# PSUM layout of the projection prologue (transposed x and h groups) in a raw-semaphore GNN + residual + LayerNorm kernel

A Trainium2 kernel in raw Bass, reviewed for correctness before it was run.

## The reference

~~~python
import numpy as np
import jax
import jax.numpy as jnp
def _softmax(x, axis=-1):
    return jax.nn.softmax(x, axis=axis)
def _gelu(x):
    return jax.nn.gelu(x, approximate=True)
def _silu(x):
    return jax.nn.silu(x)
def _sigmoid(x):
    return jax.nn.sigmoid(x)
def _layernorm(x, axis=-1, eps=1e-05):
    m = jnp.mean(x, axis=axis, keepdims=True)
    v = jnp.var(x, axis=axis, keepdims=True)
    return (x - m) / jnp.sqrt(v + eps)
def _scatter_add(tgt, idx, src, axis=0):
    return tgt.at[idx].add(src)
def _segment_sum(src, seg, n):
    return jax.ops.segment_sum(src, seg, n)
kernel_name = 'mk_adj_resnorm_d1_adj_r2_2981d6'
def setup_inputs(seed: int=0):
    np.random.seed(seed)
    _w = jnp.asarray
    def _rec_inputs():
        import jax
        import jax.numpy as jnp
        _gk = jax.random.key(seed)
        x = -0.000929 + 1 * jax.random.normal(jax.random.fold_in(_gk, 1), (8192, 64), jnp.float32)
        _w = (1.0 + jnp.arange(8192, dtype=jnp.float32)) ** (-0.5)
        _w = _w / _w.mean()
        _pij = jnp.clip(0.00195312 * _w[:, None] * _w[None, :], 0.0, 1.0)
        _a = jax.random.uniform(jax.random.fold_in(_gk, 2), (8192, 8192)) < _pij
        _a = jnp.logical_or(_a, jnp.eye(8192, dtype=bool))
        _af = _a.astype(jnp.float32)
        _af = _af * jax.random.uniform(jax.random.fold_in(_gk, 3), (8192, 8192), jnp.float32, 0.05, 1)
        adj = _af
        return (x, adj)
    x, adj = _rec_inputs()
    def _L0_gnn_setup():
        import jax, jax.numpy as jnp
        import numpy as np
        N = 8192
        F_IN = 64
        F_OUT = 64
        key = jax.random.key(seed)
        k1, k2, k3 = jax.random.split(key, 3)
        inp = jax.random.normal(k1, (N, F_IN), dtype=jnp.float32)
        adj = jax.random.uniform(k2, (N, N), dtype=jnp.float32)
        limit = np.sqrt(6.0 / (F_IN + F_OUT)).astype(np.float32)
        W = jax.random.uniform(k3, (F_IN, F_OUT), dtype=jnp.float32, minval=-limit, maxval=limit)
        b = jnp.zeros((F_OUT,), dtype=jnp.float32)
        return {'input': inp, 'adj': adj, 'W': W, 'b': b}
    _L0_gnn_all = _L0_gnn_setup()
    _L0_gnn_in = {k: v for k, v in _L0_gnn_all.items() if k in ('W', 'b')}
    del _L0_gnn_all
    return {'x': x, 'adj': adj, 'L0_gnn_W': _L0_gnn_in['W'], 'L0_gnn_b': _L0_gnn_in['b']}
def reference(x, adj, L0_gnn_W, L0_gnn_b):
    import jax
    import jax.numpy as jnp
    def _L0_gnn_ref(input, adj, W, b):
        import jax, jax.numpy as jnp
        import numpy as np
        N = 8192
        F_IN = 64
        F_OUT = 64
        h = input @ W
        out = adj @ h + b
        return out
    x = _layernorm(x + _L0_gnn_ref(x, adj, L0_gnn_W, L0_gnn_b), axis=-1)
    return x
_drawn_inputs = setup_inputs
def setup_inputs(seed=0):
    import zlib
    import numpy as np
    out = dict(_drawn_inputs(seed))
    spreads = {'L0_gnn_b': (0.0, 0.1)}
    factors = {}
    for name, (base, spread) in spreads.items():
        noise = np.random.default_rng([zlib.crc32(name.encode()), seed]).standard_normal(out[name].shape)
        drawn = base * np.exp(spread * noise) if base else spread * noise
        out[name] = jnp.asarray(drawn.astype(out[name].dtype))
    for name, factor in factors.items():
        out[name] = (out[name] * factor).astype(out[name].dtype)
    return out
~~~

## The kernel before

This version failed with a data race:

~~~text
PsumBankConflict: PSUM bank conflict (core 0): Activation READ(h_ps0) and the earlier PE WRITE(h_ps0) both use PSUM bank 5, partitions 0-31, and nothing orders them: the earlier instruction is PE instruction #27 and engine Activation is only synchronized with PE instructions through #16. Two engines may not access one 2048-byte PSUM bank within the same 32-partition quadrant at the same time, reads included and whether or not their bytes overlap (here partitions 0-127 on PE and 0-127 on Activation): the bank is one single-ported RAM per partition and the hardware does not arbitrate. On trn2 the NEFF runs to completion and NRT reports TRAINIUM_NC_ERROR_TYPE_PSUM_COLLISION (NRT_EXEC_COMPLETED_WITH_ERR, code 1004), a colliding read can return corrupted data and a colliding Activation or DVE write is mostly dropped; measured for every pairing of a PE write, an Activation read or write and a DVE read or write in one block, clean across quadrants and across banks. Order the two with a semaphore wait, or put them on different banks. (neuron-cc's scheduler fences such pairs, in a pass concourse does not run; Tile serializes the accesses to each PSUM bank.)
Prior Instruction I-742 :  PE Matmult out=[dt.float32@h_ps0_set+448:[[512, 128], [1, 64]]] in=[dt.float32@w2_set:[[64, 64], [1, 64]], dt.float32@x_t_set+896:[[1024, 64], [1, 128]]] start_tensor_calc=True stop_tensor_calc=True tile_size=(64, 128) tile_position=(0, 0) 
[cut]
~~~

~~~python
import concourse.bass as bass
from concourse import mybir
from contextlib import ExitStack
def gnn_residual_layernorm(nc: bass.Bass, x: bass.AP, adj: bass.AP, w: bass.AP, bias: bass.AP, out: bass.AP):
    fp32 = mybir.dt.float32
    ALU = mybir.AluOpType
    ACT = mybir.ActivationFunctionType
    P = 128
    SQ = 32
    NQ = P // SQ
    N, F = x.shape
    QUAD = N // NQ
    CHUNKS = QUAD // SQ
    ROWS = 512
    BLOCKS = N // ROWS
    SUB = ROWS // SQ
    TILES = ROWS // P
    WIDTH = 256
    PIECES = QUAD // WIDTH
    CPP = WIDTH // SQ
    CPT = CPP // 2
    RAW = 4
    TRN = 4
    PAIRS = CHUNKS // 2
    GROUP = 4
    GROUPS = PAIRS // GROUP
    EPS = 1e-5
    assert PIECES % RAW == 0 and PIECES % TRN == 0 and CHUNKS * F * 4 == CPP * ROWS * 4
    ctx = ExitStack()
    with ctx:
        def sb(name, shape):
            return ctx.enter_context(nc.sbuf_tensor(name, shape, fp32))
        def pb(name, shape):
            return ctx.enter_context(nc.psum_tensor(name, shape, fp32))
        def sem(name):
            return ctx.enter_context(nc.semaphore(name))
        raw = sb("raw", [P, RAW, SUB, WIDTH])
        trn = sb("trn", [P, TRN, CPP, SUB, SQ])
        h = sb("h", [P, CHUNKS, F])
        x_chunks = trn[:, TRN - 1, :, :, :].rearrange("p c s q -> p (c s q)")
        x_rows = sb("x_rows", [P, BLOCKS, TILES * F])
        x_t = sb("x_t", [P, 2, GROUP * P])
        w2 = sb("w2", [P, F])
        bias_all = sb("bias_all", [P, TILES, F])
        ident = sb("ident", [P, P])
        fold = sb("fold", [P, F])
        sum_t = sb("sum_t", [P, 2, ROWS])
        y = sb("y", [P, 2, TILES, F])
        centred = sb("centred", [P, 2, TILES, F])
        normed = sb("normed", [P, 2, TILES, F])
        stats = sb("stats", [P, 2, TILES, 6])
        moments = sb("moments", [P, 2, TILES, 2])
        var_eps = sb("var_eps", [P, 2, TILES])
        rstd = sb("rstd", [P, 2, TILES])
        minus_half = sb("minus_half", [P, TILES])
        eps = sb("eps", [P, TILES])
        acc = [pb(f"acc{i}", [P, ROWS]) for i in range(2)]
        rows_ps = pb("rows_ps", [P, TILES, F])
        xt_ps = [pb(f"xt_ps{i}", [P, GROUP * P]) for i in range(2)]
        h_ps = [pb(f"h_ps{i}", [P, 2, GROUP * F]) for i in range(2)]
        x_landed = sem("x_landed")
        w_landed = sem("w_landed")
        bias_landed = sem("bias_landed")
        rows_landed = sem("rows_landed")
        piece_landed = [sem(f"piece_landed{i}") for i in range(RAW)]
        consts_zeroed = sem("consts_zeroed")
        consts_ready = sem("consts_ready")
        bias_added = sem("bias_added")
        x_transposed = sem("x_transposed")
        x_t_ready = sem("x_t_ready")
        h_done = sem("h_done")
        h_ready = sem("h_ready")
        half_ready = sem("half_ready")
        piece_used = sem("piece_used")
        sum_ready = sem("sum_ready")
        rows_ready = sem("rows_ready")
        y_ready = sem("y_ready")
        moments_ready = sem("moments_ready")
        var_eps_ready = sem("var_eps_ready")
        rstd_ready = sem("rstd_ready")
        centred_ready = sem("centred_ready")
        normed_ready = sem("normed_ready")
        stored = [sem(f"stored{i}") for i in range(2)]
        adj_v = adj.rearrange("(b s q) (a k w) -> b a k q s w", s=SUB, q=SQ, a=NQ, k=PIECES)
        x_v = x.rearrange("(a c r) k -> a r c k", a=NQ, r=SQ)
        x_rows_v = x.rearrange("(b p t) k -> p b (t k)", b=BLOCKS, t=TILES)
        out_v = out.rearrange("(b p t) k -> b p t k", b=BLOCKS, t=TILES)
        block = ctx.enter_context(nc.Block())
        def over_blocks(engine, body):
            for parity in range(2):
                body(parity, parity, True)
            with nc.Fori(1, BLOCKS // 2, 1, engines=[engine]) as i:
                for parity in range(2):
                    body(i * 2 + parity, parity, False)
        def load_quadrants(eng, b, k, first, quadrants):
            if not (first and k < RAW):
                eng.wait_ge(half_ready, (b * PIECES + k - RAW + 1) * 2)
            for a in quadrants:
                eng.dma_start(raw[a * SQ:(a + 1) * SQ, k % RAW, :, :], adj_v[b, a, k]).then_inc(
                    piece_landed[k % RAW], 16)
        @block.sync
        def _(sp):
            for a in range(NQ):
                sp.dma_start(x_chunks[a * SQ:(a + 1) * SQ, :].rearrange("p (c k) -> p c k", k=F),
                             x_v[a]).then_inc(x_landed, 16)
            def body(b, parity, peeled):
                first = peeled and parity == 0
                for k in range(PIECES):
                    load_quadrants(sp, b, k, first, (0, 1))
            over_blocks(mybir.EngineType.SP, body)
        @block.scalar
        def _(act):
            def keep_h(g):
                act.wait_ge(h_done, g + 1)
                for e in range(2):
                    last = nc.scalar.copy(
                        h[:, :, :].rearrange("p (g n e) f -> p g e n f", e=2, n=GROUP)[:, g, e],
                        h_ps[e][:, g % 2, :].rearrange("p (n f) -> p n f", f=F))
                last.then_inc(h_ready, 1)
            act.dma_start(w2[0:F, :], w).then_inc(w_landed, 16)
            act.dma_start(w2[F:2 * F, :], w).then_inc(w_landed, 16)
            for k in range(RAW):
                load_quadrants(act, 0, k, True, (2, 3))
            for g in range(GROUPS):
                act.wait_ge(x_transposed, g + 1)
                if g >= 2:
                    act.wait_ge(h_done, g - 1)
                nc.scalar.copy(x_t[:, g % 2, :], xt_ps[g % 2][:, :]).then_inc(x_t_ready, 1)
                if g >= 1:
                    keep_h(g - 1)
            keep_h(GROUPS - 1)
            def body(b, parity, peeled):
                first = peeled and parity == 0
                for k in range(PIECES):
                    if not (first and k < RAW):
                        load_quadrants(act, b, k, first, (2, 3))
                    if k == 6 and not first:
                        evacuate(b - 1, 1 - parity)
            def evacuate(b, parity):
                act.wait_ge(piece_used, (b + 1) * PIECES)
                nc.scalar.copy(sum_t[:, parity, :], acc[parity][:, :]).then_inc(sum_ready, 1)
            over_blocks(mybir.EngineType.Activation, body)
            evacuate(BLOCKS - 1, 1)
        @block.tensor
        def _(pe):
            pe.wait_ge(consts_ready, 1)
            pe.wait_ge(x_landed, 16 * NQ)
            pe.wait_ge(w_landed, 32)
            def h_group(g):
                pe.wait_ge(x_t_ready, g + 1)
                if g >= 2:
                    pe.wait_ge(h_ready, g - 1)
                for n in range(GROUP):
                    for e in range(2):
                        last = nc.tensor.matmul(h_ps[e][:, g % 2, n * F:(n + 1) * F],
                                                x_t[e * F:(e + 1) * F, g % 2, n * P:(n + 1) * P],
                                                w2[e * F:(e + 1) * F, :], start=True, stop=True)
                last.then_inc(h_done, 1)
            for g in range(GROUPS):
                if g >= 2:
                    pe.wait_ge(x_t_ready, g - 1)
                for n in range(GROUP):
                    at = (g * GROUP + n) * 2 * F
                    last = nc.tensor.transpose(xt_ps[g % 2][:, n * P:(n + 1) * P],
                                               x_chunks[:, at:at + 2 * F], ident[:, :])
                last.then_inc(x_transposed, 1)
                if g >= 1:
                    h_group(g - 1)
            h_group(GROUPS - 1)
            def body(b, parity, peeled):
                first = peeled and parity == 0
                for k in range(PIECES):
                    if first:
                        pe.wait_ge(h_ready, GROUPS)
                    if k == 0 and not peeled:
                        pe.wait_ge(sum_ready, b - 1)
                    for half in range(2):
                        pe.wait_ge(half_ready, (b * PIECES + k) * 2 + half + 1)
                        for c in range(CPT):
                            cc = half * CPT + c
                            chunk = k * CPP + cc
                            e = chunk % 2
                            last = nc.tensor.matmul(
                                acc[parity][e * F:(e + 1) * F, :], h[:, chunk, :],
                                trn[:, k % TRN, cc, :, :].rearrange("p s q -> p (s q)"),
                                start=(chunk < 2), stop=(chunk >= CHUNKS - 2))
                    last.then_inc(piece_used, 1)
                    if k == 3 and not first:
                        to_rows(b - 1, 1 - parity, peeled)
            def to_rows(b, parity, zeroth):
                pe.wait_ge(sum_ready, b + 1)
                if not zeroth:
                    pe.wait_ge(y_ready, b)
                for t in range(TILES):
                    last = nc.tensor.matmul(rows_ps[:, t, :],
                                            sum_t[:, parity, :].rearrange("m (p t) -> m t p", t=TILES)[:, t, :],
                                            fold[:, :], start=True, stop=True)
                last.then_inc(rows_ready, 1)
            over_blocks(mybir.EngineType.PE, body)
            to_rows(BLOCKS - 1, 1, False)
        @block.vector
        def _(dve):
            def add_rows(b, parity):
                dve.wait_ge(rows_ready, b + 1)
                nc.vector.tensor_tensor(y[:, parity, :, :].rearrange("p t f -> p (t f)"),
                                        rows_ps[:, :, :].rearrange("p t f -> p (t f)"),
                                        x_rows[:, b, :], ALU.add).then_inc(y_ready, 1)
            def row_stats(b, parity):
                dve.wait_ge(y_ready, b + 1)
                for t in range(TILES):
                    nc.vector.bn_stats(stats[:, parity, t, :], y[:, parity, t, :])
            def row_moments(b, parity):
                dve.drain()
                for t in range(TILES):
                    last = nc.vector.bn_aggr(moments[:, parity, t, :], stats[:, parity, t, :])
                last.then_inc(moments_ready, 1)
            def body(b, parity, peeled):
                first = peeled and parity == 0
                for k in range(PIECES):
                    if first and k < RAW:
                        dve.wait_ge(piece_landed[k % RAW], 16 * NQ)
                    else:
                        dve.wait_ge(piece_landed[k % RAW], (b * (PIECES // RAW) + k // RAW + 1) * 16 * NQ)
                    if first and k == TRN - 1:
                        dve.wait_ge(x_transposed, GROUPS)
                    if not (first and k < TRN):
                        dve.wait_ge(piece_used, b * PIECES + k - TRN + 1)
                    for half in range(2):
                        c = half * CPT
                        nc.vector.transpose(
                            trn[:, k % TRN, c:c + CPT, :, :],
                            raw[:, k % RAW, :, c * SQ:(c + CPT) * SQ].rearrange("p s (c r) -> p c s r", r=SQ),
                        ).then_inc(half_ready, 1)
                    if not first:
                        if k == 4:
                            if peeled:
                                dve.wait_ge(bias_added, 1)
                            add_rows(b - 1, 1 - parity)
                        elif k == 5:
                            row_stats(b - 1, 1 - parity)
                        elif k == 6:
                            row_moments(b - 1, 1 - parity)
            over_blocks(mybir.EngineType.DVE, body)
            add_rows(BLOCKS - 1, 1)
            row_stats(BLOCKS - 1, 1)
            row_moments(BLOCKS - 1, 1)
        @block.gpsimd
        def _(pool):
            pool.memset(ident[:, :], 0.0).then_inc(consts_zeroed, 1)
            pool.memset(fold[:, :], 0.0).then_inc(consts_zeroed, 1)
            pool.memset(minus_half[:, :], -0.5).then_inc(consts_zeroed, 1)
            pool.memset(eps[:, :], EPS).then_inc(consts_zeroed, 1)
            pool.wait_ge(consts_zeroed, 4)
            pool.affine_select(out=ident[:, :], in_=ident[:, :], compare_op=ALU.not_equal, fill=1.0,
                               base=0, pattern=[[-1, P]], channel_multiplier=1).then_inc(consts_zeroed, 1)
            pool.affine_select(out=fold[:, :], in_=fold[:, :], compare_op=ALU.not_equal, fill=1.0,
                               base=0, pattern=[[-1, F]], channel_multiplier=1).then_inc(consts_zeroed, 1)
            pool.wait_ge(consts_zeroed, 6)
            pool.affine_select(out=fold[:, :], in_=fold[:, :], compare_op=ALU.not_equal, fill=1.0,
                               base=-F, pattern=[[-1, F]], channel_multiplier=1).then_inc(consts_ready, 1)
            pool.dma_start(bias_all[:, :, :], bias.rearrange("(a b f) -> a b f", a=1, b=1).to_broadcast([P, TILES, F])
                           ).then_inc(bias_landed, 16)
            pool.dma_start(x_rows[:, :, :], x_rows_v).then_inc(rows_landed, 16)
            pool.wait_ge(bias_landed, 16)
            pool.wait_ge(rows_landed, 16)
            for b in range(BLOCKS):
                last = pool.tensor_tensor(x_rows[:, b, :], x_rows[:, b, :],
                                          bias_all[:, :, :].rearrange("p t f -> p (t f)"), ALU.add)
            last.then_inc(bias_added, 1)
            def normalise(b, parity, first):
                pool.wait_ge(moments_ready, b + 1)
                pool.tensor_tensor(var_eps[:, parity, :], moments[:, parity, :, 1], eps[:, :],
                                   ALU.add).then_inc(var_eps_ready, 1)
                pool.wait_ge(var_eps_ready, b + 1)
                pool.tensor_tensor(rstd[:, parity, :], var_eps[:, parity, :], minus_half[:, :],
                                   ALU.pow).then_inc(rstd_ready, 1)
                pool.wait_ge(rstd_ready, b + 1)
                if not first:
                    pool.wait_ge(stored[parity], (b // 2) * 16)
                pool.tensor_tensor(centred[:, parity, :, :], y[:, parity, :, :],
                                   moments[:, parity, :, 0:1].to_broadcast([P, TILES, F]),
                                   ALU.subtract).then_inc(centred_ready, 1)
                pool.wait_ge(centred_ready, b + 1)
                pool.tensor_tensor(normed[:, parity, :, :], centred[:, parity, :, :],
                                   rstd[:, parity, :].rearrange("p (t a) -> p t a", a=1).to_broadcast([P, TILES, F]),
                                   ALU.mult).then_inc(normed_ready, 1)
                pool.wait_ge(normed_ready, b + 1)
                pool.dma_start(out_v[b], normed[:, parity, :, :]).then_inc(stored[parity], 16)
            normalise(0, 0, True)
            normalise(1, 1, True)
            with nc.Fori(1, BLOCKS // 2, 1, engines=[mybir.EngineType.Pool]) as i:
                for parity in range(2):
                    normalise(i * 2 + parity, parity, False)
            for parity in range(2):
                pool.wait_ge(stored[parity], BLOCKS // 2 * 16)
_INS = ['x', 'adj', 'L0_gnn_W', 'L0_gnn_b']
_OUTS = [((8192, 64), 'float32')]
def kernel(**inputs):
    import numpy as _np
    import concourse.bacc as _bacc
    from concourse import mybir as _mybir
    from concourse.bass_utils import run_bass_kernel_spmd as _run
    nc = _bacc.Bacc("TRN2", target_bir_lowering=False, num_devices=1)
    arrays, args = {}, []
    for name in _INS:
        a = _np.ascontiguousarray(inputs[name])
        arrays[f"in_{name}_dram"] = a
        args.append(nc.dram_tensor(f"in_{name}_dram", a.shape, _mybir.dt.from_np(a.dtype), kind="ExternalInput").ap())
    for i, (shape, dtype) in enumerate(_OUTS):
        dt = _mybir.dt.from_np(_np.dtype(dtype))
        args.append(nc.dram_tensor(f"out_{i}_dram", shape, dt, kind="ExternalOutput").ap())
    gnn_residual_layernorm(nc, *args)
    r = _run(nc, [arrays], core_ids=[0])
    return r.results[0]["out_0_dram"]
~~~

## The change

The kernel computes `layernorm(x + adj @ (x @ W) + b)` on five engines synchronised by hand-placed semaphores. It projects x into `h` in a pipelined prologue, then streams `adj` in 512-row blocks through VectorE transposes and TensorE accumulation. The change gives each of the two in-flight h groups its own pair of PSUM tensors, so ScalarE can drain one group while TensorE fills the other. To stay within eight banks, the prologue's transposes borrow the two accumulator tensors, which are idle until the main loop.

~~~diff
--- before.py
+++ after.py
@@ -55,10 +55,10 @@
         minus_half = sb("minus_half", [P, TILES])
         eps = sb("eps", [P, TILES])
         acc = [pb(f"acc{i}", [P, ROWS]) for i in range(2)]
         rows_ps = pb("rows_ps", [P, TILES, F])
-        xt_ps = [pb(f"xt_ps{i}", [P, GROUP * P]) for i in range(2)]
-        h_ps = [pb(f"h_ps{i}", [P, 2, GROUP * F]) for i in range(2)]
+        xt_ps = acc
+        h_ps = [[pb(f"h_ps{g}{e}", [P, GROUP * F]) for e in range(2)] for g in range(2)]
         x_landed = sem("x_landed")
         w_landed = sem("w_landed")
         bias_landed = sem("bias_landed")
         rows_landed = sem("rows_landed")
@@ -114,9 +114,9 @@
                 act.wait_ge(h_done, g + 1)
                 for e in range(2):
                     last = nc.scalar.copy(
                         h[:, :, :].rearrange("p (g n e) f -> p g e n f", e=2, n=GROUP)[:, g, e],
-                        h_ps[e][:, g % 2, :].rearrange("p (n f) -> p n f", f=F))
+                        h_ps[g % 2][e][:, :].rearrange("p (n f) -> p n f", f=F))
                 last.then_inc(h_ready, 1)
             act.dma_start(w2[0:F, :], w).then_inc(w_landed, 16)
             act.dma_start(w2[F:2 * F, :], w).then_inc(w_landed, 16)
             for k in range(RAW):
@@ -151,9 +151,9 @@
                 if g >= 2:
                     pe.wait_ge(h_ready, g - 1)
                 for n in range(GROUP):
                     for e in range(2):
-                        last = nc.tensor.matmul(h_ps[e][:, g % 2, n * F:(n + 1) * F],
+                        last = nc.tensor.matmul(h_ps[g % 2][e][:, n * F:(n + 1) * F],
                                                 x_t[e * F:(e + 1) * F, g % 2, n * P:(n + 1) * P],
                                                 w2[e * F:(e + 1) * F, :], start=True, stop=True)
                 last.then_inc(h_done, 1)
             for g in range(GROUPS):
~~~

## The check

The check is the build for the chip, then a run in the instruction-level simulator with its race detector on. The run must end, and the outputs must be finite and agree with the reference within bounds. The ways it can end:

A. it passes
B. a data race: two accesses to the same memory (SBUF, PSUM or DRAM) that nothing orders, a PSUM bank conflict among them
C. a semaphore race: a wait that different increments can meet, or an increment or clear that is not ordered with a wait and can change what the wait sees
D. deadlock or hang: instructions wait on each other for ever, whether the build finds the cycle, the simulator stops, or the run times out
E. NaN or inf turns up in an output or on the way
F. wrong values: finite, but they differ from the reference by more than the check allows
G. a read of memory that was never written or still holds another tile's data, or an access out of bounds
H. the build refuses the kernel: no space, an operand or instruction that the hardware rules do not allow, or a check of the builder such as low-precision accumulation
I. the chip stops the program with an error

## The review, before the run

**The reported conflict.** PE #27 is `h_group(1)`, n=3, e=0. It wrote the second half of `h_ps0` while `keep_h(0)` read the first half of the same bank. Now `keep_h(g)` reads `h_ps[g % 2][e]` while PE writes the other pair. Reuse two groups later is held by `pe.wait_ge(h_ready, g - 1)`.

**Bank count.** Each h tensor is 1 KiB. The earlier report puts `h_ps0` wholly in bank 5, which fits each PSUM tensor getting its own bank. Then acc takes 2 banks, `rows_ps` 1 and h 4, so 7 of 8. If half-bank tensors were packed instead, `h_ps01` and `h_ps10` could share a bank and the conflict would return. The need to alias `xt_ps` argues against packing. The e=0 and e=1 row tiles also stay in separate banks.

**`xt_ps = acc`.** Transpose group g waits `x_t_ready >= g-1`, so copy g-2 has drained that bank. Before the main loop, `h_group(7)` waits `x_t_ready >= 8` and `body` waits `h_ready >= 8`. Every prologue read of both acc banks therefore precedes the first accumulation, and `start=(chunk < 2)` opens each partition half afresh. Safe.

**Prologue liveness.** `x_t` reuse waits `h_done >= g-1`. Tracing g=0..3 on PE and Act shows no cycle. `x_chunks` lies in trn slot 3, and DVE waits `x_transposed >= 8` before writing there.

**Main loop.**
- `raw`: piece idx waits `half_ready >= (idx-3)*2`, so idx-4 has been read. Safe.
- `piece_landed`: four DMAs per slot and round, and the next round is gated by `half_ready`. No mixed increments.
- `trn`: DVE waits `piece_used >= idx-3`. Safe.
- `acc`: PE waits `sum_ready >= b-1` from block 2 on; Act waits `piece_used`. Safe.
- `sum_t`: `evacuate(b)` waits for all of block b, after `to_rows(b-2)` in PE order. Safe.
- `rows_ps`: `rows_ready` forward, `y_ready` back. Safe.
- `to_rows` at k=3 needs an evacuation at Act's k=6. That load needs only pieces through k=2 transposed, so no deadlock.
- `stats`: `dve.drain()` stands between `bn_stats` and `bn_aggr`.
- `normed`: guarded by `stored[parity]`.

**Least trusted: `y` and `moments`, shared by DVE and Pool.** Both have two parity slots. The forward edge exists: `pool.wait_ge(moments_ready, b + 1)`. The return edge must tell DVE that Pool has finished with the slot.

`add_rows(2, 0)` runs in block 3 at k=4 and overwrites `y[:, 0]`. `normalise(0)` reads that slot in the `centred` subtraction. `add_rows` waits only `rows_ready >= 3`.

Following that back, `rows_ready` comes from PE, which waits on `sum_ready` (Act), `y_ready` (DVE) and `half_ready` (DVE). Act waits on `piece_used` and `half_ready`; SP waits on `half_ready`. Pool's `var_eps_ready`, `rstd_ready`, `centred_ready`, `normed_ready` and `stored` are waited on only by Pool. The sole Pool increment that DVE sees is `bias_added`, which precedes every `normalise`. The `Fori` loops name one engine each, so the code asks for no joint barrier.

Hence the DVE write of `y[:, 0]` for block 2 is unordered with Pool's read for block 0. `bn_aggr` into `moments[:, 0]` at k=6 has the same hole against Pool's reads. In time there are nearly two blocks of slack, so values would probably be right. The detector's earlier message, however, judges by synchronisation ("only synchronized with PE instructions through #16"), not by distance in time. The Trainium skill's "Trainium Architecture — The Big Picture" likewise says engines synchronise only through semaphores. A wait on `centred_ready >= b-1` before `add_rows(b)` would close `y`. `moments` is closed by the same wait, since its last Pool read is in that same subtraction.

**Numerics and layout.** The pair order `(g n e)`, the `fold` sum over both partition halves and the `(p t)` row order agree with the output view. Everything is fp32, with population variance plus eps. Safe.

Chances: A 0.10, B 0.83, C 0.01, D 0.015, E 0.005, F 0.015, G 0.01, H 0.01, I 0.005.
Forecast: B

## The result

The version failed with a data race.

~~~text
RaceCondition: Single-core race (core 0)
WRITE(y) without proper synchronization with prior op READ(y) which is Pool instruction #33, but this WRITE is only synchronized with Pool instructions through #30.
Prior Instruction I-1626 :  PL TensorTensor wait:S[rstd_ready]>=1 out=[dt.float32@centred_set:[[512, 128], [1, 256]]] in=[dt.float32@y_set:[[512, 128], [1, 256]], dt.float32@moments_set:[[16, 128], [2, 4], [0, 64]]] op=AluOpType.subtract  update:S[centred_ready]++1
Current Instruction I-1535 : DVE TensorTensor out=[dt.float32@y_set:[[512, 128], [1, 256]]] in=[dt.float32@rows_ps_set:[[256, 128], [1, 256]], dt.float32@x_rows_set:R[DVE_tmp_1540][[4096, 128], [1, 256]]] op=AluOpType.add  update:S[y_ready]++1
~~~

## The repair

A later version passed the same check. Against the failing version:

~~~diff
--- before.py
+++ after.py
@@ -200,7 +200,9 @@
             to_rows(BLOCKS - 1, 1, False)
         @block.vector
         def _(dve):
-            def add_rows(b, parity):
+            def add_rows(b, parity, zeroth):
+                if not zeroth:
+                    dve.wait_ge(centred_ready, b - 1)
                 dve.wait_ge(rows_ready, b + 1)
                 nc.vector.tensor_tensor(y[:, parity, :, :].rearrange("p t f -> p (t f)"),
                                         rows_ps[:, :, :].rearrange("p t f -> p (t f)"),
@@ -235,13 +237,13 @@
                         if k == 4:
                             if peeled:
                                 dve.wait_ge(bias_added, 1)
-                            add_rows(b - 1, 1 - parity)
+                            add_rows(b - 1, 1 - parity, peeled)
                         elif k == 5:
                             row_stats(b - 1, 1 - parity)
                         elif k == 6:
                             row_moments(b - 1, 1 - parity)
             over_blocks(mybir.EngineType.DVE, body)
-            add_rows(BLOCKS - 1, 1)
+            add_rows(BLOCKS - 1, 1, False)
             row_stats(BLOCKS - 1, 1)
             row_moments(BLOCKS - 1, 1)
         @block.gpsimd
~~~

## Why

**The fault.** VectorE writes the two-slot buffer `y` in `add_rows`, and Pool reads it in `normalise`. The forward edge exists: `pool.wait_ge(moments_ready, b + 1)`. No edge returns from Pool to VectorE to say that the slot is free. In the failing version `add_rows` begins with `dve.wait_ge(rows_ready, b + 1)` and then writes `y[:, parity, :, :]`.

`rows_ready` comes from PE, which by then depends on ScalarE and VectorE but not on any `normalise`. Of Pool's semaphores, `var_eps_ready`, `rstd_ready`, `centred_ready`, `normed_ready` and `stored` are waited on by Pool alone. VectorE's latest knowledge of Pool is therefore `dve.wait_ge(bias_added, 1)`.

**Reading the message.** The prior read waits `S[rstd_ready]>=1`, so b + 1 = 1 and it belongs to `normalise(0, 0, True)`. Its output `centred_set` carries no offset, which is slot 0.

`normalise(0)` issues `var_eps`, `rstd` and `centred` in that order. If #33 is `centred`, then #31 and #32 are the other two, and #30 is the last bias add, the one that increments `bias_added`. That matches "only synchronized with Pool instructions through #30".

The write reads `x_rows_set` through a register, so it lies in the `Fori` loop; its `y_set` has no offset, so it is slot 0. Slot 0 is written by the parity-1 body, as `add_rows(b - 1, 1 - parity)` with b = 2i + 1. The first trip, i = 1, gives `add_rows(2, 0)`. Block 2's sum would replace block 0's with nothing ordering it after Pool's read.

**The repair.** The curing line is `dve.wait_ge(centred_ready, b - 1)`. Before block b is written, b - 1 `centred` operations must have completed, that is, blocks 0 to b - 2. The last of these used the same slot.
- `add_rows(1, 1)` waits for 0, which is harmless, since slot 1 has not been used yet.
- `add_rows(2, 0)` waits for 1, which is the reported read.
- `add_rows(15, 1)` waits for 14, the last being block 13.

This is a real ordering edge and not a silencing of the check. The same wait protects `moments`. `row_moments(b)` follows `add_rows(b)` in VectorE's program, and Pool's reads of `moments` are `var_eps` and `centred`; Pool reaches `centred` only after waiting for `var_eps_ready` and `rstd_ready`.

The `zeroth` argument only skips the wait for block 0, where the bound would be -1. The two edited calls pass that argument.

**Not involved.** The change to `xt_ps` and `h_ps` did not create this race: `add_rows` and `normalise` are the same in the earlier version. That version stopped in the prologue on the bank conflict, so its run did not report the `y` race. The new PSUM layout got past that conflict, and the repair leaves it untouched in a version that passes.

**Not settled.** The message prints no loop trip; i = 1 is the earliest that fits. The absolute number #30 is not reproduced by counting, only its distance to #33. The race on `moments` is not reported by any run shown; it follows from the code.

## On a chip

The hazard is real on a chip: the Trainium skill's "Trainium Architecture — The Big Picture" says that engines run independently and synchronise only through semaphores, so a late Pool could subtract and normalise a mixture of two blocks, with nothing in the code to catch it. Harm in an ordinary run looks unlikely, because `moments_ready` for block 0 comes at piece 6 of block 1 and the overwrite at piece 4 of block 3, 14 pieces later. No chip run is shown, so this rests on that page and the code.

## The review in hindsight

The review was right, and named the pair that fits the message at its earliest loop trip: the write in `add_rows(2, 0)` against the `centred` read in `normalise(0)`. The deciding step was to follow `rows_ready` back through every engine and list which Pool semaphores anyone else waits on. It found that "The sole Pool increment that DVE sees is `bias_added`, which precedes every `normalise`", and the tool's #30 agrees with that.

It also refused to let "nearly two blocks of slack" count as order, citing the earlier message's wording about synchronisation. The wait it proposed, `centred_ready >= b-1` before `add_rows(b)`, is the line of the repair.

One small imprecision: `consts_ready` also reaches VectorE, through PE and `x_transposed`. It precedes `bias_added` in Pool's program, so nothing changes.

## What to carry to other kernels

When a version fails at its first conflict, fixing that conflict says nothing about the code after it; check the untouched loop as carefully as the changed lines. For every double-buffered tile shared by two engines, name two edges: data ready for the reader, and slot free for the writer. A quick test is to list each semaphore and who waits on it: if only the incrementing engine waits on all those a consumer raises after its read, and no barrier joins the engines, no producer on another engine can know that the read is over. Distance in time is not order, and the race detector judges by order.
